# A change to a kernel

A Trainium2 kernel in raw Bass. Each change is traced through the code before it is run; then its result is given, and at the end why.

## The inputs

The reference program's inputs, by name, type and shape:

~~~text
L0_attn_x: float32 [2, 1024, 128]
L0_attn_Wq: float32 [128, 128]
L0_attn_bq: float32 [128]
L0_attn_Wk: float32 [128, 128]
L0_attn_bk: float32 [128]
L0_attn_Wv: float32 [128, 128]
L0_attn_bv: float32 [128]
L0_attn_Wa: float32 [16, 128]
L0_attn_ba: float32 [16]
L0_attn_Wb: float32 [16, 128]
L0_attn_bb: float32 [16]
L0_attn_conv_q: float32 [128, 1, 4]
L0_attn_conv_k: float32 [128, 1, 4]
L0_attn_conv_v: float32 [128, 1, 4]
L0_attn_Wo: float32 [128, 128]
L0_attn_bo: float32 [128]
L0_ffn_w_gate: float32 [352, 128]
L0_ffn_w_up: float32 [352, 128]
L0_ffn_w_down: float32 [128, 352]
L1_attn_Wqkv: float32 [128, 384]
L1_attn_bqkv: float32 [384]
L1_attn_Wproj: float32 [128, 128]
L1_attn_bproj: float32 [128]
L1_ffn_gate_w: float32 [128, 8]
L1_ffn_sh_gate: float32 [128, 256]
L1_ffn_sh_up: float32 [128, 256]
L1_ffn_sh_down: float32 [256, 128]
L1_ffn_rt_gate: float32 [8, 128, 256]
L1_ffn_rt_up: float32 [8, 128, 256]
L1_ffn_rt_down: float32 [8, 256, 128]
~~~

## The kernel

This version passes the check below. Parts that the changes do not touch are left out, as marked.

~~~python
import concourse.bass as bass
from concourse import mybir
from contextlib import ExitStack
F32 = mybir.dt.float32
BF16 = mybir.dt.bfloat16
I32 = mybir.dt.int32
ALU = mybir.AluOpType
ACT = mybir.ActivationFunctionType
AX = mybir.AxisListType
BATCH, SEQ, D = 2, 1024, 128
TOKENS = BATCH * SEQ
P = 128
TILES = TOKENS // P
BANK = 512
# ... lines 15 to 21 left out
def wait(eng, sem, value):
    if not isinstance(value, int) or value > 0:
        eng.wait_ge(sem, value)
# ... lines 25 to 36 left out
        self.nc, self.ctx, self.stage = nc, ctx, 0
# ... lines 38 to 44 left out
    def sb(self, name, shape, dt=F32, ctx=None):
        return (ctx or self.ctx).enter_context(self.nc.sbuf_tensor(name, shape, dt))
# ... lines 47 to 61 left out
    def __init__(self, k, tag, ctx, xn=None):
# ... lines 63 to 97 left out
class Quant:
# ... lines 99 to 108 left out
    def spread(self, ap):
        return ap.unsqueeze(2).to_broadcast([P, self.nb, QBLOCK])
    STEPS = 7
    def on_vector(self, ch, src, slot, s_y):
        nc, xs, magic = self.nc, self.xs[:, :], self.magic[:, slot, :]
        ch.link(nc.vector.tensor_reduce(self.amax[:, :], self.blocks(src), AX.X, ALU.max, apply_absolute_value=True))
        ch.link(nc.vector.tensor_scalar(self.scale[:, slot, :], self.amax[:, :], 1.0 / 6.0, 1e-12, ALU.mult, ALU.max))
        ch.link(nc.vector.reciprocal(self.inv[:, :], self.scale[:, slot, :]))
        ch.link(nc.vector.tensor_tensor(self.blocks(xs), self.blocks(src), self.spread(self.inv[:, :]), ALU.mult))
# ... lines 118 to 122 left out
    def on_gpsimd_scale(self, dst, slot):
        return self.nc.gpsimd.tensor_tensor(self.blocks(dst), self.blocks(self.y[:, slot, :]),
                                            self.spread(self.scale[:, slot, :]), ALU.mult)
def prepare(k, x_in, w_gate, w_up, w_down):
    nc = k.nc
    with ExitStack() as ctx:
# ... lines 129 to 133 left out
        s_x, s_w, s_zero = k.sem("s_x"), k.sem("s_w"), k.sem("s_zero")
        s_dve, s_y, s_round, s_wq, s_tp = (k.sem(n) for n in ("s_wdve", "s_wy", "s_wround", "s_wq", "s_wtp"))
        k.s_x = s_x
        with nc.Block() as block:
            @block.sync
            def _(sp):
                sp.dma_start(raw[:, 6 * D:], w_down).then_inc(s_w, 16)
                for m, w in enumerate((w_gate, w_up)):
                    sp.dma_start(raw[:, (3 * m) * D:(3 * m + 2) * D].rearrange("p (t c) -> p t c", t=2),
                                 w[0:2 * P, :].rearrange("(t p) c -> p t c", p=P)).then_inc(s_w, 16)
                    sp.dma_start(raw[0:FF - 2 * P, (3 * m + 2) * D:(3 * m + 3) * D], w[2 * P:FF, :]).then_inc(s_w, 16)
# ... lines 145 to 157 left out
            def _(dve):
# ... lines 159 to 162 left out
                dve.wait_ge(s_w, 5 * 16)
                q.on_vector(ch, raw[:, :], 0, s_y)
            @block.tensor
            def _(pe):
                pe.wait_ge(k.s_ident, 2)
                pe.wait_ge(s_wq, 1)
                for m in range(2):
                    for t, (o, n) in enumerate(KT):
                        nc.tensor.transpose(tp[:, m, o:o + n], quantised[0:n, (3 * m + t) * D:(3 * m + t + 1) * D],
                                            k.ident[0:n, 0:n])
                for t, (o, n) in enumerate(KT):
# ... lines 174 to 183 left out
def fp4_ffn(k, tag):
# ... lines 185 to 189 left out
    with ExitStack() as ctx:
        W2 = 2 * FF
        ln = Norm(k, tag, ctx)
        xqT = k.sb(f"xqT{tag}", [P, TOKENS], ctx=ctx)
# ... lines 194 to 203 left out
        names = ("s_ldve", "s_xdve", "s_xy", "s_xround", "s_xq", "s_xtp", "s_xqT", "s_gu", "s_silu", "s_h", "s_hdve", "s_hy",
                 "s_hround", "s_hq", "s_htp", "s_hqT", "s_yd", "s_res")
        (s_ldve, s_xdve, s_xy, s_xround, s_xq, s_xtp, s_xqT, s_gu, s_silu, s_h, s_hdve, s_hy, s_hround, s_hq, s_tp, s_hqT,
         s_yd, s_res) = (k.sem(f"{n}{tag}") for n in names)
        with nc.Block() as block:
            @block.vector
            def _(dve):
                chx, chh = Chain(dve, s_xdve), Chain(dve, s_hdve)
                def quantise_x(g):
                    wait(dve, ln.s_xn, (g + 1) * XTILES)
                    wait(dve, s_xq, g - 1)
                    qx.on_vector(chx, ln.xn[:, g * XTILES:(g + 1) * XTILES, :].rearrange("p t c -> p (t c)"), g % 2, s_xy)
                def quantise_h(j):
# ... lines 217 to 219 left out
                    wait(dve, s_hq, j - 1)
# ... lines 221 to 225 left out
                ln.on_vector_stats(Chain(dve, s_ldve))
# ... lines 227 to 238 left out
            def _(pool):
                def finish_x(g):
# ... lines 241 to 243 left out
                    wait(pool, s_xtp, g - 1)
                    qx.on_gpsimd_scale(xq[:, g % 2, :], g % 2).then_inc(s_xq, 1)
                def finish_h(j):
# ... lines 247 to 249 left out
                    wait(pool, s_tp, j)
# ... lines 251 to 259 left out
            def _(pe):
                def turn_x(g, evicted):
                    pe.wait_ge(s_xq, g + 1)
                    wait(pe, s_hqT, evicted)
                    wait(pe, s_xqT, g - 1)
# ... lines 265 to 267 left out
                def gate_up(j):
                    pe.wait_ge(s_xqT, j // 2 + 1)
                    wait(pe, s_h, j)
# ... lines 271 to 275 left out
                def turn_h(j):
                    pe.wait_ge(s_hq, j + 1)
                    pe.wait_ge(s_xqT, XG if j > 1 else XG - 1)
                    wait(pe, s_hqT, j)
                    for s in range(2):
                        for t, (o, n) in enumerate(KT):
                            ins = nc.tensor.transpose(tp[0:n, s, t * P:(t + 1) * P], hq[:, s, o:o + n], k.ident[:, :])
                    ins.then_inc(s_tp, 1)
                def project(j):
                    pe.wait_ge(s_hqT, j + 1)
                    wait(pe, s_res, j - 1)
                    for s in range(2):
                        for t, (o, n) in enumerate(KT):
# ... lines 289 to 303 left out
            def _(act):
# ... lines 305 to 307 left out
                def gate(j):
                    act.wait_ge(s_gu, j + 1)
                    wait(act, s_h, j)
                    nc.scalar.activation(silu[:, :, :], gu[:, :, 0, 0:FF], ACT.Silu).then_inc(s_silu, 1)
                def hidden_columns(j):
                    act.wait_ge(s_tp, j + 1)
                    wait(act, s_yd, j)
# ... lines 315 to 326 left out
def store(k, out):
    nc = k.nc
    s_out = k.sem("s_out")
    with nc.Block() as block:
        @block.sync
        def _(sp):
            sp.dma_start(out.rearrange("b (t p) c -> p (b t) c", p=P), k.x[:, :, :]).then_inc(s_out, 16)
            sp.wait_ge(s_out, 16)
HEADS = 16
DH = D // HEADS
TAPS = 4
CHUNK = 32
CHUNKS = SEQ // CHUNK
# ... lines 340 to 367 left out
def delta_constants(k, ctx):
# ... lines 369 to 371 left out
    k.ones = k.sb("ones", [P, P], ctx=ctx)
    k.pick = k.sb("pick", [P, DH, P], ctx=ctx)
    k.place = k.sb("place", [P, DH, P], ctx=ctx)
    s_m, s_v = k.sem("s_mask"), k.sem("s_maskv")
    with nc.Block() as block:
        @block.gpsimd
        def _(pool):
            nc.gpsimd.memset(k.ones[:, :], 1.0).then_inc(s_m, 1)
# ... lines 380 to 382 left out
            nc.gpsimd.affine_select(out=m3(k.same_head), in_=m3(k.ones), compare_op=ALU.is_ge, fill=0.0, base=0,
                                    pattern=[[-DH, HEADS], [0, DH]], channel_multiplier=1).then_inc(s_m, 1)
            pool.wait_ge(s_m, 3)
            nc.gpsimd.affine_select(out=m3(k.same_head), in_=m3(k.same_head), compare_op=ALU.is_ge, fill=0.0,
                                    base=DH - 1, pattern=[[DH, HEADS], [0, DH]], channel_multiplier=-1).then_inc(s_m, 1)
        @block.vector
        def _(dve):
            dve.wait_ge(k.s_ident, 2)
            dve.wait_ge(s_m, 4)
            nc.vector.tensor_reduce(k.channel[:, :], k.ident[:, :].rearrange("p (h e) -> p e h", e=DH), AX.X,
                                    ALU.add).then_inc(s_v, 1)
            dve.wait_ge(s_v, 1)
# ... lines 395 to 398 left out
def delta_attention(k, w, tag="_d"):
    nc = k.nc
    v3 = lambda ap: ap.rearrange("p (n t) -> p n t", t=CHUNK)
    with ExitStack() as ctx:
        delta_constants(k, ctx)
        qT = k.sb("qT", [P, TOKENS], ctx=ctx)
        kT = k.sb("kT", [P, TOKENS], ctx=ctx)
        decay = k.sb("decay", [P, TOKENS], ctx=ctx)
        nab = k.sb("nab", [P, TOKENS], ctx=ctx)
        bv = k.sb("bv", [P, TOKENS], ctx=ctx)
        woT = k.sb("woT", [P, P], ctx=ctx)
        bo = k.sb("bo_row", [1, P], ctx=ctx)
        s_w = k.sem("s_dw")
        with ExitStack() as inner:
            xnT = k.sb("xnT_d", [P, TOKENS], ctx=inner)
            wT = k.sb("d_wT", [P, 3, P], ctx=inner)
            gT = k.sb("d_gT", [P, 2, HEADS], ctx=inner)
# ... lines 416 to 418 left out
            with nc.Block() as block:
                @block.sync
                def _(sp):
                    for m, name in enumerate("qkv"):
                        sp.dma_start(wT[:, m, :], w[f"w{name}T"]).then_inc(s_w, 16)
                        sp.dma_start(bias[:, m:m + 1], w[f"b{name}"]).then_inc(s_w, 16)
                        sp.dma_start(taps[:, m, :], w[f"conv_{name}"]).then_inc(s_w, 16)
                    for m, name in enumerate("ab"):
                        sp.dma_start(gT[:, m, :], w[f"w{name}T"]).then_inc(s_w, 16)
                        sp.dma_start(bias[:, 3 + m:4 + m], w[f"b{name}"]).then_inc(s_w, 16)
                    sp.dma_start(woT[:, :], w["woT"]).then_inc(s_w, 16)
                    sp.dma_start(bo[:, :], w["bo"]).then_inc(s_w, 16)
                    sp.wait_ge(s_w, 15 * 16)
            transposed_norm(k, tag, xnT)
            delta_inputs(k, inner, xnT, wT, gT, gwide, bias, taps, qT, kT, decay, nab, bv)
        with ExitStack() as inner:
# ... lines 435 to 437 left out
            z = k.ps("z", [P, TOKENS], ctx=inner)
            delta_starts(k, hist, qT, z)
            oT = k.sb("oT", [P, TOKENS], ctx=inner)
            delta_out(k, hist, z, v3, oT, woT, bo)
def delta_inputs(k, ctx, xnT, wT, gT, gwide, bias, taps, qT, kT, decay, nab, bv):
    nc = k.nc
    PAD = SEQ + TAPS
    LEAD = TAPS // 2
    NB = TOKENS // BANK
    with ExitStack() as inner:
        pad = k.sb("pad", [P, 3, BATCH, PAD], ctx=inner)
        conv = k.sb("conv", [P, 3, BATCH, SEQ], ctx=inner)
        act_out = k.sb("act_out", [P, 3, TOKENS], ctx=inner)
        sq = k.sb("sq", [P, 2, TOKENS], ctx=inner)
        beta = k.sb("beta", [P, TOKENS], ctx=inner)
# ... lines 453 to 462 left out
        with nc.Block() as block:
            @block.gpsimd
            def _(pool):
                nc.gpsimd.memset(pad[:, :, :, 0:LEAD], 0.0)
                nc.gpsimd.memset(pad[:, :, :, LEAD + SEQ:PAD], 0.0).then_inc(s_pad, 1)
                nc.gpsimd.tensor_copy(from_row[:, :, :], k.ident[0:NN, 0:NN].unsqueeze(2).to_broadcast([NN, NN, P]))
# ... lines 469 to 471 left out
                for m in range(2):
                    nc.gpsimd.tensor_copy(gwide[:, m, :].rearrange("p (h d) -> p h d", d=DH),
                                          gT[:, m, :].unsqueeze(2).to_broadcast([P, HEADS, DH])).then_inc(s_g, 1)
# ... lines 475 to 504 left out
            def _(act):
                for n in range(3 * NB):
                    m, c = n // NB, n % NB
                    act.wait_ge(s_pj, n + 1)
                    b, o = c * BANK // SEQ, c * BANK % SEQ
                    nc.scalar.activation(pad[:, m, b, LEAD + o:LEAD + o + BANK], ps[:, n % 4, :], ACT.Silu,
                                         bias=bias[:, m:m + 1]).then_inc(s_sil, 1)
                for n in range(3 * BATCH):
                    m, b = n // BATCH, n % BATCH
                    act.wait_ge(s_cv, n + 1)
                    dst = act_out[:, m, b * SEQ:(b + 1) * SEQ]
                    nc.scalar.activation(dst, conv[:, m, b, :], ACT.Silu).then_inc(s_act, 1)
                    if m < 2:
                        act.wait_ge(s_act, n + 1)
                        nc.scalar.square(sq[:, m, b * SEQ:(b + 1) * SEQ], dst).then_inc(s_sq, 1)
# ... lines 520 to 527 left out
            def _(dve):
                ch = Chain(dve, s_dve)
                dve.wait_ge(s_pad, 1)
                for n in range(3 * BATCH):
                    m, b = n // BATCH, n % BATCH
                    dve.wait_ge(s_sil, (n + 1) * (SEQ // BANK))
                    dst = conv[:, m, b, :]
                    ch.link(nc.vector.tensor_scalar(dst, pad[:, m, b, 0:SEQ], taps[:, m, 0:1], None, ALU.mult))
                    for j in range(1, TAPS):
                        ins = nc.vector.scalar_tensor_tensor(dst, pad[:, m, b, j:j + SEQ], taps[:, m, j:j + 1], dst,
# ... lines 538 to 549 left out
                for n in range(NN):
                    m, c = n // NB, n % NB
                    dve.wait_ge(s_back, n + 1)
                    at = slice(c * BANK, (c + 1) * BANK)
                    nc.vector.tensor_tensor((qT, kT)[m][:, at], act_out[:, m, at], ps2[:, n % 4, :],
                                            ALU.mult).then_inc(s_fin, 1)
def delta_keys(k, kT, hist):
    nc = k.nc
    NB = TOKENS // BANK
    PERB = BANK // CHUNK
# ... lines 560 to 587 left out
def delta_scan(k, hist, decay, nab, bv, v3):
    nc = k.nc
    WIDE = NC * DH
    with ExitStack() as ctx:
# ... lines 592 to 601 left out
        spread = lambda ap: ap.unsqueeze(2).to_broadcast([P, NC, DH])
        def at(ap, t):
            return v3(ap)[:, :, t]
        def before(kind, t):
            return start[:, kind, :] if t == 0 else hist[:, kind, t - 1, :]
        with nc.Block() as block:
            @block.gpsimd
            def _(pool):
                nc.gpsimd.memset(start[:, 0, :], 0.0).then_inc(s_init, 1)
                nc.gpsimd.tensor_copy(by_chunk(start[:, 1, :]), k.channel[:, :].unsqueeze(1).to_broadcast([P, NC, DH])
                                      ).then_inc(s_init, 1)
                pool.wait_ge(s_init, 2)
                for t in range(CHUNK):
                    wait(pool, s_state1, t)
                    nc.gpsimd.tensor_tensor(by_chunk(decayed[:, 1, :]), by_chunk(before(1, t)), spread(at(decay[:, :], t)),
                                            ALU.mult).then_inc(s_dec1, 1)
                    wait(pool, s_state0, t)
                    nc.gpsimd.tensor_tensor(by_chunk(decayed[:, 0, :]), by_chunk(before(0, t)), spread(at(decay[:, :], t)),
# ... lines 620 to 627 left out
            def _(dve):
                dve.wait_ge(s_init, 2)
                for t in range(CHUNK):
                    key = hist[:, 0, t, :]
                    wait(dve, s_state0, t)
                    nc.vector.tensor_tensor(prod[:, 0, :], before(0, t), key, ALU.mult).then_inc(s_prod, 1)
                    wait(dve, s_state1, t)
# ... lines 635 to 638 left out
                    nc.vector.tensor_tensor(wt[:, 1, :], sk[:, 1, :], at(nab[:, :], t), ALU.mult).then_inc(s_wt1, 1)
                    nc.vector.tensor_reduce(sk[:, 0, :], by_chunk(prod[:, 0, :]), AX.X, ALU.add).then_inc(s_sk, 1)
                    dve.wait_ge(s_sk, 2 * t + 2)
                    nc.vector.tensor_tensor(wt[:, 0, :], sk[:, 0, :], at(nab[:, :], t), ALU.mult).then_inc(s_wt0, 1)
                    dve.wait_ge(s_wt0, 2 * t + 1)
                    nc.vector.tensor_tensor(wt[:, 0, :], wt[:, 0, :], at(bv[:, :], t), ALU.add).then_inc(s_wt0, 1)
# ... lines 645 to 651 left out
def delta_starts(k, hist, qT, z):
    nc = k.nc
    LAST = CHUNK - 1
    with ExitStack() as ctx:
# ... lines 656 to 664 left out
        def spread(kind, c):
            return (fin[:, kind, c % 4].rearrange("p b (h e) -> p b h e", e=DH),
                    ends[:, kind, :, c, :].unsqueeze(2).to_broadcast([P, BATCH, HEADS, DH]))
        with nc.Block() as block:
# ... lines 669 to 676 left out
            def _(pe):
                def wide(kind, c, b):
                    return fin[:, kind, c % 4, b, :]
                def z_of(c):
                    pe.wait_ge(s_S, c + 1)
                    for b in range(BATCH):
                        o = b * SEQ + c * CHUNK
# ... lines 684 to 704 left out
            def _(dve):
                def weigh_own(t):
                    st = hist[:, 0, t, :].rearrange("p (n e) -> p n e", e=DH)
                    qv = qT[:, :].rearrange("p (n t) -> p n t", t=CHUNK)[:, :, t].unsqueeze(2).to_broadcast([P, NC, DH])
# ... lines 709 to 734 left out
def delta_out(k, hist, z, v3, oT, woT, bo):
    nc = k.nc
    NB = TOKENS // BANK
    PERB = BANK // CHUNK
    PER_TILE = BANK // P
    with ExitStack() as ctx:
        ps = k.ps("out_ps", [P, NB, BANK], ctx=ctx)
        s_weighed, s_ready, s_o, s_copied, s_y = (k.sem(n) for n in ("s_weighed", "s_ready", "s_o", "s_ocopied", "s_y"))
        rows = hist[:, :, :, :].rearrange("p k t (n e) -> p k n t e", e=DH)
        with nc.Block() as block:
            @block.tensor
            def _(pe):
                def sums(kind, c, start, stop):
                    for e in range(DH):
                        ins = nc.tensor.matmul(ps[:, c, :], k.place[:, e, :], rows[:, kind, c * PERB:(c + 1) * PERB, :, e],
                                               start=start and e == 0, stop=stop and e == DH - 1)
                    return ins
                def project(c):
                    pe.wait_ge(s_copied, c + 1)
                    pe.wait_ge(s_weighed, NB)
                    for n in range(PER_TILE):
# ... lines 756 to 758 left out
                        ins = nc.tensor.matmul(y, k.ones[0:1, :], bo[:, :], start=False, stop=True)
# ... lines 760 to 772 left out
            def _(dve):
                for c in range(NB):
                    at = slice(c * PERB, (c + 1) * PERB)
                    own, other = (hist[:, kind, :, :].rearrange("p t (n e) -> p t n e", e=DH)[:, :, at, :] for kind in range(2))
                    zv = v3(z[:, :])[:, at, :].rearrange("p n t -> p t n").unsqueeze(3).to_broadcast([P, CHUNK, PERB, DH])
# ... lines 778 to 793 left out
SLOTS = TILES + EXPERTS
class Moe:
    def __init__(self, k, ctx):
# ... lines 797 to 801 left out
        self.before = k.sb("m_before", [P, P], ctx=ctx)
        self.ones = k.sb("m_ones", [P, P], ctx=ctx)
# ... lines 804 to 806 left out
        self.s_w, self.s_c = k.sem("s_mw"), k.sem("s_mc")
        self.LOADS = 7
    def load(self, k, w):
        nc = k.nc
        with nc.Block() as block:
            @block.sync
            def _(sp):
                sp.dma_start(self.router[:, :], w["gate_w"]).then_inc(self.s_w, 16)
                sp.dma_start(self.shared_gu[:, 0, :], w["sh_gate"]).then_inc(self.s_w, 16)
                sp.dma_start(self.shared_gu[:, 1, :], w["sh_up"]).then_inc(self.s_w, 16)
                sp.dma_start(self.shared_down[:, :, :], w["sh_down"].rearrange("(t p) c -> p t c", p=P)).then_inc(self.s_w, 16)
                for m, name in enumerate(("rt_gate", "rt_up")):
                    sp.dma_start(self.gu[:, :, m * INNER:(m + 1) * INNER], w[name].rearrange("e p i -> p e i")).then_inc(self.s_w, 16)
                sp.dma_start(self.down[:, :, :].rearrange("p e (t c) -> p e t c", c=D),
                             w["rt_down"].rearrange("e (t p) c -> p e t c", p=P)).then_inc(self.s_w, 16)
            @block.gpsimd
            def _(pool):
                nc.gpsimd.memset(self.ones[:, :], 1.0).then_inc(self.s_c, 1)
                pool.wait_ge(self.s_c, 1)
                nc.gpsimd.affine_select(out=self.before[:, :], in_=self.ones[:, :], compare_op=ALU.is_gt, fill=0.0,
# ... lines 827 to 830 left out
def moe_ffn(k, moe, rows_dram, result_dram, tag):
    nc = k.nc
    with ExitStack() as ctx:
        where = k.sb(f"where{tag}", [P, TILES], I32, ctx=ctx)
        which = k.sb(f"which{tag}", [P, SLOTS], I32, ctx=ctx)
        s_scattered = k.sem(f"s_scattered{tag}")
        with ExitStack() as inner:
            xn = k.sb(f"xn{tag}", [P, TILES, D], ctx=inner)
            xnT = k.sb(f"xnT{tag}", [P, TOKENS], ctx=inner)
# ... lines 840 to 844 left out
def moe_route(k, moe, xn, xnT, xs, where, which, tag):
    nc = k.nc
    TE = [P, TILES, EXPERTS]
    with ExitStack() as ctx:
# ... lines 849 to 861 left out
        with nc.Block() as block:
            @block.tensor
            def _(pe):
                pe.wait_ge(moe.s_w, moe.LOADS * 16)
# ... lines 866 to 872 left out
                nc.tensor.matmul(counts[:, 1, 0:TILES * EXPERTS], moe.ones[:, :], hot, start=True, stop=True).then_inc(s_cnt, 1)
# ... lines 874 to 878 left out
            def _(dve):
                ch = Chain(dve, s_dve)
                wide = lambda t, shape: t.unsqueeze(2).to_broadcast(shape)
# ... lines 882 to 885 left out
                ch.link(nc.vector.tensor_tensor(ordered[:, :, :], eq[:, :, :], moe.falling[:, :].unsqueeze(1).to_broadcast(TE), ALU.mult))
# ... lines 887 to 893 left out
                for step in (1, 2, 4, 8):
                    src, dst = upto[a], upto[1 - a]
                    ch.mark(nc.vector.tensor_copy(dst[:, 0:step, :], src[:, 0:step, :]))
                    ch.link(nc.vector.tensor_tensor(dst[:, step:, :], src[:, step:, :], src[:, 0:TILES - step, :], ALU.add))
# ... lines 898 to 901 left out
                ch.link(nc.vector.tensor_tensor(more[:, :, :], wide(total[:, TILES - 1, :], [P, EXPERTS, TILES]),
                                                moe.full[:, :].unsqueeze(1).to_broadcast([P, EXPERTS, TILES]), ALU.is_gt))
                ch.link(nc.vector.tensor_reduce(tiles[0][:, :], more[:, :, :], AX.X, ALU.add))
                for n, step in enumerate((1, 2, 4)):
                    src, dst = tiles[n], tiles[n + 1]
                    ch.mark(nc.vector.tensor_copy(dst[:, 0:step], src[:, 0:step]))
                    ch.link(nc.vector.tensor_tensor(dst[:, step:], src[:, step:], src[:, 0:EXPERTS - step], ALU.add))
                ch.mark(nc.vector.tensor_tensor(ended[:, :, :], tiles[3][:, :].unsqueeze(1).to_broadcast([P, SLOTS, EXPERTS]),
# ... lines 910 to 920 left out
def moe_shared(k, moe, xnT, xs, where, rows_dram, s_scattered, tag):
    nc = k.nc
    NB = TOKENS // BANK
# ... lines 924 to 979 left out
def moe_routed(k, moe, where, which, rows_dram, result_dram, tag):
# ... lines 981 to 983 left out
    with ExitStack() as ctx:
        rows = k.sb(f"rows{tag}", [P, SLOTS, D], ctx=ctx)
# ... lines 986 to 995 left out
        names = ("s_rowsall", "s_tx", "s_xT", "s_rgu", "s_rsilu", "s_rh", "s_th", "s_hT", "s_ry", "s_rres", "s_stored", "s_backall")
        s_rows, s_tx, s_xT, s_gu, s_silu, s_h, s_th, s_hT, s_y, s_res, s_stored, s_back = (k.sem(f"{n}{tag}") for n in names)
# ... lines 998 to 1000 left out
        with nc.Block() as block:
            @block.sync
            def _(sp):
                for n in range(LOADS):
                    sp.dma_start(rows[:, n * PART:(n + 1) * PART, :], tiled(rows_dram)[:, n * PART:(n + 1) * PART, :]).then_inc(s_rows[n], 16)
# ... lines 1006 to 1009 left out
            def _(pe):
                def to_columns(j):
                    pe.wait_ge(s_rows[j // PART], 16)
                    if j >= 2:
                        pe.wait_ge(s_xT, j - 1)
                    nc.tensor.transpose(tpx[:, j % 2, 0:P], rows[:, j, :], k.ident[:, :]).then_inc(s_tx, 1)
                def gate_up(j):
                    pe.wait_ge(s_xT, j + 1)
# ... lines 1018 to 1053 left out
            def _(act):
                def columns(j):
# ... lines 1056 to 1058 left out
                    nc.scalar.copy(rowsT[:, j % 2, :], tpx[:, j % 2, 0:P]).then_inc(s_xT, 1)
# ... lines 1060 to 1095 left out
                pool.wait_ge(s_stored, 16 * LOADS)
                for t in range(TILES):
                    nc.gpsimd.indirect_dma_start(out=back[:, t, :], out_offset=None, in_=result_dram[:, :],
                                                 in_offset=bass.IndirectOffsetOnAxis(ap=where[:, t:t + 1], axis=0)).then_inc(s_back[t // 4], 16)
def clear_rows(k, rows_dram):
    nc = k.nc
    s_z, s_c = k.sem("s_zeroed"), k.sem("s_cleared")
    with ExitStack() as ctx:
        zero = k.sb("zero", [P, D], ctx=ctx)
        with nc.Block() as block:
            @block.vector
            def _(dve):
                nc.vector.memset(zero[:, :], 0.0).then_inc(s_z, 1)
            @block.sync
            def _(sp):
                sp.wait_ge(s_z, 1)
                sp.dma_start(rows_dram.rearrange("(s p) c -> p s c", p=P),
                             zero[:, :].unsqueeze(1).to_broadcast([P, SLOTS, D])).then_inc(s_c, 16)
# ... lines 1114 to 1125 stand in the diff
NST, NMX = len(PIECES), len(MAXIMA)
ALONE = BANK // P
AHEAD = NMX + 5
SETTLE = 3
# ... lines 1130 to 1136 stand in the diff
    return min(HEADS * NMX, AHEAD + (u + 1) * NMX // NST)
ENDED = min(u for u in range(HEADS * NST) if maxima_due(u) == HEADS * NMX)
def rows_due(u):
    return HEADS if u >= ENDED + SETTLE else max(0, (maxima_due(u) - SETTLE) // NMX)
def values_due(u):
    if u >= HEADS * NST - 1:
        return HEADS * QT
    done = max(0, u + 1 - BEHIND)
    return done // NST * QT + sum((j, 1) in PIECES[:done % NST] for j in range(QT))
def outs_due(u):
    return values_due(u - 1) // QT
def ring_table():
    order, m = [], 0
    for u in range(-1, HEADS * NST):
        if u >= 0:
            order.append((0, u))
        while m < maxima_due(u):
            order.append((1, m))
            m += 1
    place = {x: n for n, x in enumerate(order)}
    return {x: (n % SLOTS_ST, order[n - SLOTS_ST] if n >= SLOTS_ST else None) for x, n in place.items()}
def causal_attention(k, w, parts_dram, tag="_c"):
    nc = k.nc
    NB = TOKENS // BANK
    NQK = 2 * NB
    RING = 4
    ring = ring_table()
    with ExitStack() as ctx:
        QA = k.sb("QA", [P, HEADS, SEQ], BF16, ctx=ctx)
        KA = k.sb("KA", [P, HEADS, SEQ], BF16, ctx=ctx)
        V = k.sb("V", [P, BATCH, QT, HEADS, DH + 1], ctx=ctx)
        wqkv = k.sb("c_wqkv", [P, 3 * D], ctx=ctx)
        wp = k.sb("c_wp", [P, D], ctx=ctx)
        bias = k.sb("c_bias", [P, 2], ctx=ctx)
        wide = k.sb("c_wide", [P, 2, D], ctx=ctx)
        zb = k.sb("c_zb", [P, P], BF16, ctx=ctx)
        shifted = k.sb("c_shifted", [P, 6, P], BF16, ctx=ctx)
        idm = k.sb("c_idm", [P, 2, P], BF16, ctx=ctx)
        future = k.sb("c_future", [P, 2, P], BF16, ctx=ctx)
        sel = k.sb("c_sel", [P, DH, HEADS, DH], ctx=ctx)
        xnT = k.sb("xnT_c", [P, TOKENS], ctx=ctx)
        rest = k.sb("qk_rest", [P, RING, BANK], ctx=ctx)
        parts = k.sb("qk_parts", [P, RING, PARTS, BANK], BF16, ctx=ctx)
        negmax = k.sb("negmax", [P, 2, QT, BATCH], ctx=ctx)
# ... lines 1181 to 1186 stand in the diff
        OT = k.sb("OT", [P, 2, BANK], ctx=ctx)
        YT = k.sb("YT", [P, BATCH, SEQ], ctx=ctx)
        den = k.sb("c_den", [P, 2 * P], ctx=ctx)
        rec = k.sb("c_rec", [P, 2 * P], ctx=ctx)
# ... lines 1191 to 1199 stand in the diff
         s_y) = (
            k.sem(n) for n in ("s_mx", "s_nm", "s_neg", "s_split", "s_ms", "s_tm", "s_tme", "s_row", "s_st", "s_pt",
                               "s_mk", "s_av", "s_ot", "s_den", "s_crec", "s_bc", "s_yn", "s_cy"))
        s_yt = [k.sem("s_yt0"), k.sem("s_yt1")]
        NOUT = 8
        def slot_of(x):
            return bank[:, 2 * ring[x][0]:2 * ring[x][0] + 2, :]
        def free_slot(eng, x):
            before = ring[x][1]
            if before is not None:
                eng.wait_ge((s_pt, s_nm)[before[0]], before[1] + 1)
        def piece(u):
            h, (j, par) = u // NST, PIECES[u % NST]
            f = first_block(j, par)
            return h, j, par, f, (QT // 2 - f) * P
        with nc.Block() as block:
            @block.sync
            def _(sp):
                sp.dma_start(wqkv[:, :], w["wqkv"]).then_inc(s_w, 16)
                for m in range(2):
                    sp.dma_start(bias[:, m:m + 1], w["bqkv"][m * D:(m + 1) * D].rearrange("(p a) -> p a", a=1)).then_inc(s_w, 16)
                sp.dma_start(wide[:, 0, :], w["bqkv"][2 * D:].rearrange("(a n) -> a n", a=1).to_broadcast([P, D])).then_inc(s_w, 16)
                sp.dma_start(wide[:, 1, :], w["bproj"].rearrange("(a n) -> a n", a=1).to_broadcast([P, D])).then_inc(s_w, 16)
                sp.dma_start(wp[:, :], w["wproj"]).then_inc(s_w, 16)
# ... lines 1224 to 1242 stand in the diff
                        o = HALFP * b + MAXROW
                        sp.dma_start(QA[o:o + PARTS, h, :], nrows[b * PARTS * QT:(b + 1) * PARTS * QT, :]).then_inc(s_row, 16)
                def send_out(h):
                    sp.wait_ge(s_ot, h + 1)
                    for par in range(2):
                        for b in range(BATCH):
                            g = 2 * par + b
                            dst = YT[h * DH:(h + 1) * DH, b, :].rearrange("p (n two c) -> p two n c", two=2, c=P)[:, par]
                            sp.dma_start(dst, OT[32 * g:32 * g + DH, h % 2, :].rearrange("p (n c) -> p n c", c=P)).then_inc(s_yt[h % 2], 16)
                            sp.dma_start(den[h * DH + 2 * g:h * DH + 2 * g + 2, :], OT[32 * g + DH:32 * g + DH + 1, h % 2, :]
                                         ).then_inc(s_yt[h % 2], 16)
                rows = outs = 0
# ... lines 1255 to 1260 stand in the diff
                        outs += 1
# ... lines 1262 to 1267 stand in the diff
                nc.gpsimd.tensor_copy(sel[:, :, :, :], k.ident[:, :].rearrange("p (h s) -> p s h", s=DH).unsqueeze(3).to_broadcast(
                    [P, DH, HEADS, DH])).then_inc(s_set, 1)
                pool.wait_ge(s_set, 5)
                for n, base in enumerate((0, HALFP, -HALFP)):
                    nc.gpsimd.affine_select(out=shifted[:, n, :], in_=zb[:, :], compare_op=ALU.not_equal, fill=1.0, base=base,
                                            pattern=[[-1, P]], channel_multiplier=1).then_inc(s_set, 1)
                    nc.gpsimd.affine_select(out=shifted[:, 3 + n, :], in_=zb[:, :], compare_op=ALU.is_ge, fill=MASKED, base=base,
                                            pattern=[[-1, P]], channel_multiplier=1).then_inc(s_set, 1)
                pool.wait_ge(s_set, 11)
                for n, t in enumerate((idm, future)):
                    for half, s, shift in ((0, 0, 0), (0, 1, 1), (1, 0, 2), (1, 1, 0)):
                        at = slice(HALFP * half, HALFP * (half + 1))
                        nc.gpsimd.tensor_copy(t[at, s, :], shifted[at, 3 * n + shift, :]).then_inc(s_set, 1)
                pool.wait_ge(s_set, 19)
# ... lines 1282 to 1291 stand in the diff
                                        ALU.add).then_inc(s_bias, 1)
                def split(h):
                    pool.wait_ge(s_neg, h + 1)
                    wait(pool, s_tm, h - 1)
                    nm, lf, q = negmax[:, h % 2].rearrange("p i b -> p b i"), left[:, :, :], nparts[:, h % 2]
                    z = zeros[:, :].rearrange("p (b i) -> p b i", i=QT)
                    nc.gpsimd.tensor_tensor(q[:, :, 0, :], nm, z, ALU.add).then_inc(s_split, 1)
                    pool.wait_ge(s_split, 3 * h + 1)
                    nc.gpsimd.tensor_tensor(lf, nm, q[:, :, 0, :], ALU.subtract).then_inc(s_split, 1)
                    pool.wait_ge(s_split, 3 * h + 2)
                    nc.gpsimd.tensor_tensor(q[:, :, 1, :], lf, z, ALU.add).then_inc(s_split, 1)
                    pool.wait_ge(s_split, 3 * h + 3)
                    nc.gpsimd.tensor_tensor(q[:, :, 2, :], lf, q[:, :, 1, :], ALU.subtract).then_inc(s_ms, 1)
                def causal(u):
                    h, j, par, f, n = piece(u)
                    if par == j % 2:
                        pool.wait_ge(s_pt, u + 1)
                        diag = PT[:, u % PRING, :, 0:P]
                        nc.gpsimd.affine_select(out=diag, in_=diag, compare_op=ALU.is_ge, fill=0.0, base=0,
                                                pattern=[[0, BATCH], [1, P]], channel_multiplier=-1).then_inc(s_mk, 1)
                rows = 0
                for u in range(-1, HEADS * NST):
                    while rows < (HEADS if u >= ENDED else maxima_due(u) // NMX):
                        split(rows)
                        rows += 1
# ... lines 1317 to 1319 left out
            def _(dve):
                ln.on_vector_stats(Chain(dve, s_ldve))
                ln.on_vector_apply(dve)
                def low(n):
                    dve.wait_ge(s_mid, n + 1)
                    nc.vector.tensor_tensor(parts[:, n % RING, 2, :], rest[:, n % RING, :], parts[:, n % RING, 1, :],
                                            ALU.subtract).then_inc(s_lo, 1)
                for n in range(NQK):
                    m = n % 2
                    dve.wait_ge(s_hi, n + 1)
                    if n >= RING:
                        dve.wait_ge(s_lo, n - RING + 1)
                    nc.vector.scalar_tensor_tensor(rest[:, n % RING, :], bank[:, 4 + n % RING, :], bias[:, m:m + 1],
                                                   parts[:, n % RING, 0, :], ALU.add, ALU.subtract).then_inc(s_rest, 1)
                    if n >= 1:
                        low(n - 1)
                low(NQK - 1)
                dve.wait_ge(s_set, 4)
                for g in range(4):
                    dve.wait_ge(s_v, g + 1)
                    b, j0 = g * 4 // QT, g * 4 % QT
                    nc.vector.tensor_tensor(V[:, b, j0:j0 + 4, :, 0:DH], bank[:, g, :].rearrange("p (j h d) -> p j h d", j=4, d=DH),
                                            wide[:, 0, :].rearrange("p (h d) -> p h d", d=DH).unsqueeze(1).to_broadcast([P, 4, HEADS, DH]),
                                            ALU.add).then_inc(s_vcopy, 1)
                for m in range(HEADS * NMX):
                    h, (i, lo, hi) = m // NMX, MAXIMA[m % NMX]
                    if m % NMX == 0:
                        wait(dve, s_ms, h - 1)
                    dve.wait_ge(s_mx, m + 1)
                    dst = negmax[:, h % 2, i, :] if lo == 0 else second[:, h % 2, i - ALONE, :]
                    nc.vector.tensor_reduce(dst, slot_of((1, m))[:, :, 0:hi - lo], AX.X, ALU.max, negate=True).then_inc(s_nm, 1)
# ... lines 1351 to 1354 left out
                for r in range(2):
                    dve.wait_ge(s_yt[r], 16 * NOUT * HEADS // 2)
# ... lines 1357 to 1362 left out
                        nc.vector.tensor_tensor(y, y, bank[:, g, :].rearrange("p (n c) -> p n c", c=P), ALU.mult).then_inc(s_yn, 1)
                dve.wait_ge(s_bias, 1)
                for g in range(4):
                    dve.wait_ge(s_y, g + 1)
                    xr = k.x[:, 4 * g:4 * g + 4, :].rearrange("p t c -> p (t c)")
                    nc.vector.tensor_tensor(xr, xr, bank[:, 4 + g, :], ALU.add)
            @block.scalar
            def _(act):
                def columns(c):
                    act.wait_ge(s_t, c + 1)
                    nc.scalar.copy(xnT[:, c * BANK:(c + 1) * BANK], bank[:, c, :]).then_inc(s_xT, 1)
                def middle(n):
                    act.wait_ge(s_rest, n + 1)
                    nc.scalar.copy(parts[:, n % RING, 1, :], rest[:, n % RING, :]).then_inc(s_mid, 1)
                act.wait_ge(s_w, 6 * 16)
                columns(0)
                for n in range(NQK):
                    m, r = n % 2, n % RING
                    if m == 0 and n // 2 + 1 < NB:
                        columns(n // 2 + 1)
                    act.wait_ge(s_qk, n + 1)
                    wait(act, s_out[r], 16 * (n // RING))
                    nc.scalar.activation(parts[:, r, 0, :], bank[:, 4 + r, :], ACT.Identity, bias=bias[:, m:m + 1]).then_inc(s_hi, 1)
                    if n >= 1:
                        middle(n - 1)
                middle(NQK - 1)
                act.preload_act_table(ACT.Exp)
                def rows_out(h):
                    act.wait_ge(s_tm, h + 1)
                    wait(act, s_row, 16 * BATCH * h)
                    nc.scalar.copy(nrows[:, :], tm[0:BATCH * PARTS * QT, 0:P]).then_inc(s_tme, 1)
                def copy_out(h):
                    act.wait_ge(s_av, (h + 1) * QT)
                    wait(act, s_yt[h % 2], 16 * NOUT * (h // 2))
                    nc.scalar.copy(OT[:, h % 2, :], O).then_inc(s_ot, 1)
                rows = outs = 0
                for u in range(-1, HEADS * NST + 1):
                    if 0 <= u < HEADS * NST:
                        h, j, par, f, n = piece(u)
                        act.wait_ge(s_st, u + 1)
                        if u >= PRING:
                            hb, jb, _, _, _ = piece(u - PRING)
# ... lines 1405 to 1407 left out
                    while rows < rows_due(u):
                        rows_out(rows)
                        rows += 1
# ... lines 1411 to 1414 left out
            def _(pe):
                def turn_tiles(c):
# ... lines 1417 to 1419 left out
                    ins.then_inc(s_t, 1)
                def project(c):
                    pe.wait_ge(s_xT, c + 1)
                    for m in range(2):
                        n = 2 * c + m
                        wait(pe, s_rest, n - RING + 1)
                        nc.tensor.matmul(bank[:, 4 + n % RING, :], wqkv[:, m * D:(m + 1) * D], xnT[:, c * BANK:(c + 1) * BANK],
                                         start=True, stop=True).then_inc(s_qk, 1)
                pe.wait_ge(s_w, 6 * 16)
                turn_tiles(0)
                for c in range(NB):
                    if c + 1 < NB:
                        turn_tiles(c + 1)
                    project(c)
                for t in range(TILES):
                    ins = nc.tensor.matmul(bank[:, t // 4, (t % 4) * D:(t % 4 + 1) * D], xnT[:, t * P:(t + 1) * P], wqkv[:, 2 * D:],
                                           start=True, stop=True)
                    if t % 4 == 3:
                        ins.then_inc(s_v, 1)
                pe.wait_ge(s_vcopy, 4)
                pe.wait_ge(s_rest, NQK)
                pe.wait_ge(s_set, 19)
                def group_of(h):
                    return next(g for g, (h0, h1) in enumerate(GROUPS) if h0 <= h < h1)
                def max_item(m):
# ... lines 1445 to 1451 stand in the diff
                        at = slice(HALFP * b, HALFP * b + MAXROW)
                        ins = nc.tensor.matmul(out[:, b, 0:hi - lo], QA[at, h, i * P:(i + 1) * P], KA[at, h, lo:hi], start=True, stop=not last)
                    if last:
                        for s in range(2):
                            for b in range(BATCH):
                                at = slice(HALFP * b, HALFP * (b + 1))
                                ins = nc.tensor.matmul(out[:, b, hi - lo - P:hi - lo], idm[at, s, :], future[at, s, :],
                                                       start=False, stop=s == 1)
                    ins.then_inc(s_mx, 1)
                def max_to_rows(h):
                    pe.wait_ge(s_ms, h + 1)
                    wait(pe, s_tme, h)
                    nc.tensor.transpose(tm[0:BATCH * PARTS * QT, 0:P], nparts[:, h % 2].rearrange("p b s i -> p (b s i)"),
                                        shifted[:, 0, :]).then_inc(s_tm, 1)
                def score_item(u):
# ... lines 1467 to 1472 stand in the diff
                        at = slice(HALFP * b, HALFP * b + MAXROW + PARTS)
                        q = QA[at, h, :].rearrange("p (n two c) -> p two n c", two=2, c=P)[:, par, f:, :]
                        ins = nc.tensor.matmul(out[:, b, 0:n], KA[at, h, j * P:(j + 1) * P], q, start=True, stop=True)
                    ins.then_inc(s_st, 1)
                def value_group(a):
                    h, j = a // QT, a % QT
                    mine = [p for p in range(NST) if PIECES[p][0] == j]
                    pe.wait_ge(s_pt, h * NST + mine[-1] + 1)
                    pe.wait_ge(s_mk, a + 1)
                    if j == 0:
                        wait(pe, s_ot, h)
                    for p in mine:
                        u = h * NST + p
                        _, _, par, f, n = piece(u)
                        for b in range(BATCH):
                            g = 2 * par + b
                            ins = nc.tensor.matmul(O[32 * g:32 * g + DH + 1, f * P:], V[:, b, j, h, :], PT[:, u % PRING, b, 0:n],
                                                   start=(j == 0), stop=(j == QT - 2 + par), skip_group_check=True)
                    ins.then_inc(s_av, 1)
                maxima = rows = values = 0
                for u in range(-1, HEADS * NST):
# ... lines 1494 to 1498 left out
                    while rows < rows_due(u):
                        max_to_rows(rows)
                        rows += 1
# ... lines 1502 to 1505 left out
                for b in range(BATCH):
                    for par in range(2):
                        g = 2 * par + b
                        for half in range(2):
                            ins = nc.tensor.matmul(bank[:, g, half * 2 * P:(half + 1) * 2 * P], sel[:, 2 * g + half].rearrange("p h d -> p (h d)"),
                                                   rec[:, :], start=True, stop=True)
                        ins.then_inc(s_bc, 1)
                pe.wait_ge(s_ot, HEADS)
                for t in range(TILES):
                    if t % QT == 0:
                        pe.wait_ge(s_yn, 2 * (t // QT + 1))
                    ins = nc.tensor.matmul(bank[:, 4 + t // 4, (t % 4) * D:(t % 4 + 1) * D], YT[:, t // QT, (t % QT) * P:(t % QT + 1) * P],
                                           wp[:, :], start=True, stop=True)
                    if t % 4 == 3:
                        ins.then_inc(s_y, 1)
def build_program(nc, a, out):
    with ExitStack() as ctx:
# ... lines 1523 to 1529 stand in the diff
            clear_rows(k, rows_dram)
            k.in_stage(fp4_ffn, "_f1")
            k.in_stage(delta_attention, a)
            k.in_stage(fp4_ffn, "_f2")
        moe = Moe(k, ctx)
        moe.load(k, a)
        k.in_stage(moe_ffn, moe, rows_dram, result_dram, "_m1")
        k.in_stage(causal_attention, a, parts_dram)
        k.in_stage(moe_ffn, moe, rows_dram, result_dram, "_m2")
        store(k, out)
def kernel(**inputs):
    import numpy as np
    import concourse.bacc as bacc
    from concourse.bass_utils import run_bass_kernel_spmd
    d0 = {n[len("L0_attn_"):]: np.asarray(v) for n, v in inputs.items() if n.startswith("L0_attn_")}
    arrays = {"x": d0["x"], "woT": d0["Wo"].T, "bo": d0["bo"].reshape(1, D)}
    for n in "qkv":
# ... lines 1547 to 1560 left out
    aps = {n: nc.dram_tensor(f"in_{n}", v.shape, mybir.dt.from_np(v.dtype), kind="ExternalInput").ap()
           for n, v in arrays.items()}
    out = nc.dram_tensor("out", (BATCH, SEQ, D), F32, kind="ExternalOutput").ap()
# ... lines 1564 to 1566 left out
~~~

## The check

Each version is built for the chip and then run in the instruction-level simulator with its race detector on. The run must end, and the outputs must be finite and agree with the reference within bounds. A version can fail by a data race, a semaphore race, a deadlock, NaN or inf, wrong values, a read of memory that it has not written, or a refusal by the build. The simulator fills memory that was never written with NaN and refuses most reads of bytes that still belong to an earlier tile.

## Change 1, to the kernel above

~~~diff
--- before.py
+++ after.py
@@ -1114,12 +1114,11 @@
                 sp.wait_ge(s_c, 16)
 QT = SEQ // P
 PARTS = 3
-KPART = (0, 1, 2, 0, 1, 0)
-QPART = (0, 0, 0, 1, 1, 2)
-MAXROW = len(QPART) * DH
+COPIES = (((0, 0, 3), (3, 0, 2), (5, 0, 1)), ((3, 0, 3), (0, 1, 2), (1, 0, 1), (2, 0, 1)))
+PRODUCTS = 6
+MAXROW = PRODUCTS * DH
 HALFP = P // BATCH
 SCALE = float(DH) ** -0.5
-TWO_ONES = 1.0 + 0x3F80 / 2.0 ** 23
 MASKED = -1e30
 PIECES = [(j, par) for j in range(QT) for par in range(2) if (j + 1 - par) // 2 < QT // 2]
 MAXIMA = [(i, lo, min(lo + BANK, (i + 1) * P)) for i in range(QT) for lo in range(0, (i + 1) * P, BANK)]
@@ -1130,7 +1129,8 @@
 BEHIND = 2
 SLOTS_ST = 3
 PRING = 6
-GROUPS = ((0, 1), (1, 2), (2, 4), (4, 8), (8, 16))
+GROUPS = ((0, 1), (1, 2), (2, 4), (4, 8), (8, 12), (12, 16))
+EARLY = 3
 def first_block(j, par):
     return (j + 1 - par) // 2
 def maxima_due(u):
@@ -1181,6 +1181,7 @@
         second = k.sb("negmax_second", [P, 2, QT - ALONE, BATCH], ctx=ctx)
         left = k.sb("nm_left", [P, BATCH, QT], ctx=ctx)
         nparts = k.sb("nparts", [P, 2, BATCH, PARTS, QT], BF16, ctx=ctx)
+        ones = k.sb("c_ones", [PARTS, SEQ], BF16, ctx=ctx)
         nrows = k.sb("nrows", [BATCH * PARTS * QT, P], BF16, ctx=ctx)
         zeros = k.sb("zeros16", [P, BATCH * QT], ctx=ctx)
         PT = k.sb("PT", [P, PRING, BATCH, BANK], ctx=ctx)
@@ -1191,9 +1192,9 @@
         bank = k.ps("c_bank", [P, 8, BANK], ctx=ctx)
         ln = Norm(k, tag, ctx)
         O, tm = bank[:, 6, :], bank[:, 7, :].bitcast(BF16)
-        (s_w, s_ldve, s_t, s_xT, s_qk, s_hi, s_rest, s_mid, s_lo, s_v, s_vcopy, s_set, s_fill, s_bias) = (
+        (s_w, s_ldve, s_t, s_xT, s_qk, s_hi, s_rest, s_mid, s_lo, s_v, s_vcopy, s_set, s_fill, s_bias, s_ones) = (
             k.sem(n) for n in ("s_cw", "s_cldve", "s_ct", "s_cxT", "s_qk", "s_hi", "s_rest", "s_mid", "s_lo", "s_v",
-                               "s_vcopy", "s_cset", "s_cfill", "s_cbias"))
+                               "s_vcopy", "s_cset", "s_cfill", "s_cbias", "s_cones"))
         s_out = [k.sem(f"s_parts{r}") for r in range(RING)]
         s_gat = [k.sem(f"s_gather{g}") for g in range(len(GROUPS))]
         (s_mx, s_nm, s_neg, s_split, s_ms, s_tm, s_tme, s_row, s_st, s_pt, s_mk, s_av, s_ot, s_den, s_rec, s_bc, s_yn,
@@ -1224,19 +1225,26 @@
                 for n in range(NQK):
                     c, m = n // 2, n % 2
                     sp.wait_ge(s_lo, n + 1)
-                    sp.dma_start(parts_dram[m, :, :, :, c * BANK:(c + 1) * BANK], parts[:, n % RING, :, :]).then_inc(s_out[n % RING], 16)
+                    for s0, part, count in COPIES[m]:
+                        for s in range(count):
+                            sp.dma_start(parts_dram[m, :, s0 + s, :, c * BANK:(c + 1) * BANK],
+                                         parts[:, n % RING, part + s, :]).then_inc(s_out[n % RING], 16)
+                    if n == 0:
+                        sp.wait_ge(s_ones, 1)
+                        for b in range(BATCH):
+                            o = HALFP * b + MAXROW
+                            sp.dma_start(KA[o:o + PARTS, :, :], ones[:, :].unsqueeze(1).to_broadcast([PARTS, HEADS, SEQ])).then_inc(s_fill, 16)
                 for r in range(RING):
-                    sp.wait_ge(s_out[r], 16 * NQK // RING)
-                sp.wait_ge(s_fill, 2)
-                for g, (h0, h1) in enumerate(GROUPS):
+                    sp.wait_ge(s_out[r], 16 * PRODUCTS * NQK // RING)
+                def gather(g):
+                    h0, h1 = GROUPS[g]
                     for b in range(BATCH):
-                        at = slice(b * SEQ, (b + 1) * SEQ)
-                        for s, part in enumerate(QPART):
-                            sp.dma_start(QA[HALFP * b + s * DH:HALFP * b + (s + 1) * DH, h0:h1, :],
-                                         parts_dram[0, h0:h1, :, part, at].rearrange("h d t -> d h t")).then_inc(s_gat[g], 16)
-                        for s, part in enumerate(KPART):
-                            sp.dma_start(KA[HALFP * b + s * DH:HALFP * b + (s + 1) * DH, h0:h1, :],
-                                         parts_dram[1, h0:h1, :, part, at].rearrange("h d t -> d h t")).then_inc(s_gat[g], 16)
+                        o, at = HALFP * b, slice(b * SEQ, (b + 1) * SEQ)
+                        for m, dst in enumerate((QA, KA)):
+                            sp.dma_start(dst[o:o + MAXROW, h0:h1, :], parts_dram[m, h0:h1, :, :, at].rearrange("h s d t -> (s d) h t")
+                                         ).then_inc(s_gat[g], 16)
+                for g in range(EARLY):
+                    gather(g)
                 def send_rows(h):
                     sp.wait_ge(s_tme, h + 1)
                     for b in range(BATCH):
@@ -1255,6 +1263,8 @@
                 for u in range(-1, HEADS * NST + 1):
                     while rows < rows_due(u):
                         send_rows(rows)
+                        if EARLY + rows < len(GROUPS):
+                            gather(EARLY + rows)
                         rows += 1
                     while outs < outs_due(u):
                         send_out(outs)
@@ -1262,6 +1272,7 @@
             @block.gpsimd
             def _(pool):
                 nc.gpsimd.memset(ln.halfpow[:, :], -0.5).then_inc(s_set, 1)
+                nc.gpsimd.memset(ones[:, :], 1.0).then_inc(s_ones, 1)
                 nc.gpsimd.memset(zeros[:, :], 0.0).then_inc(s_set, 1)
                 nc.gpsimd.memset(zb[:, :], 0.0).then_inc(s_set, 1)
                 nc.gpsimd.memset(V[:, :, :, :, DH:DH + 1].rearrange("p b j h a -> p (b j h a)"), 1.0).then_inc(s_set, 1)
@@ -1282,10 +1293,6 @@
                 pool.wait_ge(ln.s_var, 1)
                 nc.gpsimd.tensor_tensor(ln.rstd[:, :], ln.var[:, :], ln.halfpow[:, :], ALU.pow).then_inc(ln.s_rstd, 1)
                 pool.wait_ge(ln.s_rstd, 1)
-                for b in range(BATCH):
-                    o = HALFP * b + 32
-                    nc.gpsimd.memset(KA[o:o + 32, :, :].rearrange("p h t -> p (h t)").bitcast(F32), TWO_ONES).then_inc(s_fill, 1)
-                    pool.wait_ge(s_fill, b + 1)
                 pool.wait_ge(s_w, 6 * 16)
                 pool.wait_ge(ln.s_xn, TILES)
                 nc.gpsimd.tensor_tensor(k.x[:, :, :], k.x[:, :, :], wide[:, 1, :].unsqueeze(1).to_broadcast([P, TILES, D]),
@@ -1445,7 +1452,7 @@
                     h, (i, lo, hi) = m // NMX, MAXIMA[m % NMX]
                     last = hi == (i + 1) * P
                     if m % NMX == 0:
-                        pe.wait_ge(s_gat[group_of(h)], 16 * 12 * BATCH)
+                        pe.wait_ge(s_gat[group_of(h)], 16 * 2 * BATCH)
                     free_slot(pe, (1, m))
                     out = slot_of((1, m))
                     for b in range(BATCH):
@@ -1467,6 +1474,8 @@
                     h, j, par, f, n = piece(u)
                     if u % NST == 0:
                         pe.wait_ge(s_row, 16 * BATCH * (h + 1))
+                        if h == 0:
+                            pe.wait_ge(s_fill, 16 * BATCH)
                     free_slot(pe, (0, u))
                     out = slot_of((0, u))
                     for b in range(BATCH):
@@ -1523,7 +1532,7 @@
         k = Kernel(nc, ctx)
         rows_dram = nc.dram_tensor("sorted_rows", (SLOTS * P, D), F32, kind="Internal").ap()
         result_dram = nc.dram_tensor("sorted_results", (SLOTS * P, D), F32, kind="Internal").ap()
-        parts_dram = nc.dram_tensor("qk_parts_dram", (2, HEADS, DH, PARTS, TOKENS), BF16, kind="Internal").ap()
+        parts_dram = nc.dram_tensor("qk_parts_dram", (2, HEADS, PRODUCTS, DH, TOKENS), BF16, kind="Internal").ap()
         with ExitStack() as first:
             k.ffn_weights(first)
             prepare(k, a["x"], a["w_gate"], a["w_up"], a["w_down"])
~~~

### Trace

1. Hunks in order.
   - KPART and QPART become `COPIES` and `PRODUCTS = 6`; MAXROW stays 48; TWO_ONES goes.
   - GROUPS grows to six; `EARLY = 3`.
   - New SBUF tile `ones` [3, 1024] bf16 and semaphore `s_ones`.
   - SP: one store per n becomes several on `s_out[n % RING]`; two DMAs fill KA rows 48..50 on `s_fill`; the final `s_out` wait and the gathers change.
   - `gather(EARLY + rows)` follows `send_rows`.
   - Pool: memset of `ones` added; memsets of KA and their `s_fill` waits removed.
   - PE: `s_gat` wait becomes 64; `s_fill` wait of 32 added at head 0.
   - `parts_dram` becomes (2, 16, 6, 8, 2048).

2. `COPIES` expanded. The loop is `for s0, part, count in COPIES[m]`, then `for s in range(count)`, storing part `part + s` at product `s0 + s`.
   - m=0: (0,0,3) gives products 0,1,2 from parts 0,1,2; (3,0,2) gives 3,4 from 0,1; (5,0,1) gives 5 from 0. Six DMAs, each product once.
   - m=1: (3,0,3) gives 3,4,5 from 0,1,2; (0,1,2) gives 0,1 from parts 1,2; (1,0,1) gives 1 from part 0; (2,0,1) gives 2 from part 0. Seven DMAs, and product 1 is written twice, by part 2 and then by part 0.
   
   If part 0 lands last, the pairs are Q0K1, Q1K0, Q2K0, Q0K0, Q1K1, Q0K2, which is the full set of six. If part 2 lands last, product 1 is Q1K2 and Q1K0 is lost.

3. Are the two writes of product 1 ordered? Trip n=1 has m=1, c=0. Its fifth DMA writes `parts_dram[1, :, 1, :, 0:512]` from part 2, and its sixth writes the same bytes from part 0. Both come from SP back to back with `.then_inc(s_out[n % RING], 16)`, and no `wait_ge` stands between them. The Trainium skill's DMA page says that two DMAs on the same engine or queue are not ordered for writing, and that only a wait on the first one's full semaphore orders them. So two DRAM writes to the same bytes are unordered. The same happens at n=3, 5 and 7. This is a data race on every schedule.

4. Final count. NB = 2048/512 = 4, NQK = 8, so each ring slot has two trips. Slots 0 and 2 hold only m=0: 2 × 6 × 16 = 192. Slots 1 and 3 hold only m=1: 2 × 7 × 16 = 224. The wait is `16 * PRODUCTS * NQK // RING` = 192. For slots 1 and 3 it can pass with 32 increments outstanding, and the gathers of KA may then read rows a store has not yet landed in. A second unordered pair, and also a wait that different sets of increments can meet.

5. Who else waits on `s_out`? ACT has `wait(act, s_out[r], 16 * (n // RING))`, and the diff does not touch it. At n=4, r=0 it waits for 16. Under the passing code one DMA gave exactly 16. Now six DMAs in flight add to `s_out[0]`, so 16 may be met by the first DMA alone, or by parts of several. ACT then runs `nc.scalar.activation(parts[:, r, 0, :], ...)` on slot 0 while the stores of products 3 and 5, which read part 0 of that slot, may still be reading. At n=5 to 7 the case is alike. The DMA page warns of this: DMAs in flight on one semaphore can fill each other's count. A write against an unfinished read, behind an ambiguous wait.

6. Does another wait protect the slot at n=4? ACT also waits for `s_qk` at 5, which PE posts after `wait(pe, s_rest, n - RING + 1)`. `s_rest` counts DVE work and says nothing of the SP stores. DVE's own write of `rest` waits on `s_lo`, again no store. DVE writes parts[..., 2, :] after `s_mid`, downstream of the same ACT wait. Nothing closes the suspicion of step 5.

7. Fill of KA. The `ones` memset posts `s_ones`; SP waits `s_ones` at 1 and issues two DMAs to partitions 48..50 and 112..114, shape [3, 16, 1024] against a broadcast source. The gathers write 0..47 and 64..111, so there is no overlap. PE waits `s_fill` at 32, which is both DMAs in full, before the first score. Score rows are `MAXROW + PARTS` = 51, so rows 51..63 are no longer written but also not read. Closed.

8. Removed Pool block: its increments on `s_fill` and its waits go together, and SP's former `s_fill` wait of 2 goes too. The `s_set` counts (5, 11, 19) are unaffected, because the new memset uses `s_ones`. Closed.

9. Gather shapes. `"h s d t -> (s d) h t"`: s steps 8 × 2048 and d steps 2048, so they merge into 48 rows. The destination is 48 partitions by heads by 1024. Each group issues 2 × 2 = 4 DMAs, 64 increments, which matches `16 * 2 * BATCH`. Closed.

10. Does the late gather deadlock? Groups 0..2 cover heads 0..3 and are issued up front. Group 3 (heads 4..7) follows row 0, group 4 follows row 1, group 5 follows row 2. MAXIMA has 4 + 8 = 12 entries, so NMX = 12. `rows_due` reaches 1 when 15 maxima are due, and 15 lie within head 1. Head 4 starts at maximum 48, long after; head 12 needs only row 2, due at 39 maxima. No cycle. Space grows by 2 KiB per partition for `ones`, small.

11. Ranking. The certain faults are the double store of product 1 at n=1 (step 3), ACT's stale count at n=4 (step 5), and the short final wait (step 4). The first is issued before ACT can reach n=4 with 16 counted, since the n=1 stores follow the n=0 stores by little issue time while a DMA needs about 2 µs to complete. It is an unordered write pair in DRAM. The wait of step 5 could instead be reported as a semaphore race, since several increments can meet it. The forecast is a data race.

Verdict before the run: it fails with a data race (chance of passing: 2 in 100).

### Result

The version failed with a semaphore race.

~~~text
SemaphoreRace: Activation (I-7061) waits for semaphore $132 s_parts0 >= 16, which can be met by SP (I-5770) (incremented it to 16) and also by SP (I-5774) (incremented it to 80): on hardware the wait may pass after either.
~~~

## Trying a fix

Steps 3 to 5 found it: Activation's wait on `s_parts0` is still 16 (I-7061), met by SP's I-5770 at 16 or I-5774 at 80, while six stores give 96. It needs the `PRODUCTS` factor; `(0, 1, 2)` needs count 1, ending the duplicate store and odd slots' 224.

~~~diff
--- before.py
+++ after.py
@@ -1115,5 +1115,5 @@
 QT = SEQ // P
 PARTS = 3
-COPIES = (((0, 0, 3), (3, 0, 2), (5, 0, 1)), ((3, 0, 3), (0, 1, 2), (1, 0, 1), (2, 0, 1)))
+COPIES = (((0, 0, 3), (3, 0, 2), (5, 0, 1)), ((3, 0, 3), (0, 1, 1), (1, 0, 1), (2, 0, 1)))
 PRODUCTS = 6
 MAXROW = PRODUCTS * DH
@@ -1389,5 +1389,5 @@
                         columns(n // 2 + 1)
                     act.wait_ge(s_qk, n + 1)
-                    wait(act, s_out[r], 16 * (n // RING))
+                    wait(act, s_out[r], 16 * PRODUCTS * (n // RING))
                     nc.scalar.activation(parts[:, r, 0, :], bank[:, 4 + r, :], ACT.Identity, bias=bias[:, m:m + 1]).then_inc(s_hi, 1)
                     if n >= 1:
~~~

Each trip now gives its slot 96, so the waits for 96 and 192 need every store. The second trip's stores follow `s_lo`, hence `s_mid` and Activation's wait, so they cannot fill the first count. The K products become parts 1, 0, 0, 0, 1, 2, which complete the six pairs without a double write. The remaining risk is a fault in the late gathers or the fill of `KA` that the first message hid; their counts of 64 and 32 agree, so a pass is likely. Chance of passing: 92 in 100.

The patched version passed the check.

The run confirms that both edits together end the reported race and hide no second fault that the check sees; nothing was run on a chip. The patch cures the fault and adds no order beyond the full set of stores that the reused slot needs. It gives up neither the split stores nor the late gathers. No run left the `COPIES` edit out, so its need for the check is not proven. By count, slots 1 and 3 would then get 112 per trip against Activation's wait of 96.

## Why change 1 failed

The message says that different increments can meet the wait. The wait for 16 counts one of six increments of 16, and the other five are ordered neither after the wait nor after the one that it counts. The Trainium skill's DMA page says likewise that DMAs in flight on one semaphore can fill each other's count. Before the change, one store per trip made 16 exact.

A chip could be harmed (not run): `nc.scalar.activation(parts[:, r, 0, :], ...)` may overwrite part 0 while the stores of products 0, 3 and 5 still read it.

The trace in hindsight. Step 5 alone found the reported wait, not steps 3 and 4 as the try has it, but step 11 ranked it second. It placed the n=1 double store first by a guess about issue time against the "about 2 µs" of a DMA, and forecast a data race. That the n=1 stores follow by little issue time is unsupported: `sp.wait_ge(s_ones, 1)`, the two fills of `KA` and SP's wait for `s_lo` at 2 stand between. Setting Activation's unchanged multiplier of 16 beside the six n=0 stores shows a wait with several ways to be met, whatever the timing. Step 5's own closing words already describe the semaphore class.

Step 3's two writes of product 1 are indeed unordered on a chip. The message does not report them, and no run shows whether the checker would. The patched version has no such pair: `(0, 1, 1), (1, 0, 1)` writes products 0 and 1 once each.

Step 4's count holds: 14 stores make 224 against 192 on slots 1 and 3. In the patched version each slot gets two trips of 96, so the unchanged final wait of 192 is the full count.

To carry over. When one DMA per trip is split into several on the same semaphore, recount every wait on that semaphore, on other engines too, against the new total per trip. An increment that the wait does not count is safe when it is ordered after the wait or after the increments that the wait counts. If it is ordered after neither and different increments can then meet the wait, the wait is a semaphore race before any question of which bytes collide.
